# A change to a kernel

A Trainium2 kernel in Tile for eight cores. Each change is traced through the code before it is run; then its result is given, and at the end why.

## The kernel

This version passes the check below.

~~~python
import concourse.bass as bass
import concourse.tile as tile
from concourse import mybir
from concourse.libnrt import (
    PhysicalAddress,
    get_dma_mask_from_physical,
    logical_to_physical_core_id,
)
from concourse.kernels.custom_comms.operand import DstId, remote_transfer
dt = mybir.dt
AF = mybir.ActivationFunctionType
ALU = mybir.AluOpType
AX = mybir.AxisListType
F32, F32R, BF16, F16, I32 = dt.float32, dt.float32r, dt.bfloat16, dt.float16, dt.int32
NODE = 128
CHIP = [list(range(8))]
SHIFT = 70.0
TWO22 = 1.5 * 4194304.0
def input_shard_spec():
    b = ("core_a", "core_b")
    return {
        "L0_attn_x": (b, "hbm", None),
        "L0_c": (b, None),
        "L1_c": (b, None),
    }
def phys_ids(slot):
    return [logical_to_physical_core_id(lg, slot, trn_type="TRN2") for lg in range(NODE)]
def peer_of(arm, rank_of):
    phys = phys_ids(arm.node_id_4 & 1)
    me_l = phys.index(arm.pa.phys)
    me_r = me_l % 8
    to_r = rank_of(me_r)
    pd = phys[me_l - me_r + to_r]
    mask = get_dma_mask_from_physical(arm.pa.phys, pd)
    pa = PhysicalAddress.from_phys(pd)
    return me_r, DstId(rid=pa.rid, pnc=pa.pnc), mask
def p2p(tc, name, src, dst_of, rank_of, acquire, n_from, nsend=16):
    same = phys_ids(0) == phys_ids(1)
    with tc.collective(replica_groups=CHIP, shared_outs=[acquire], sems=1, stream=name) as cc:
        for arm in tc.SwitchCoreId([mybir.EngineType.Pool], n=NODE if same else 4 * NODE):
            me, to, mask = peer_of(arm, rank_of)
            eng = [e for e in range(16) if mask >> e & 1][:nsend]
            assert len(eng) == nsend, (me, mask)
            cc.remote_dma_fused([
                remote_transfer(
                    dst_ids=[to], dma_engine_mask=sum(1 << e for e in eng),
                    remote_sem=cc.sems[0].sem, src=src, dst=dst_of(me),
                )
            ])
            if n_from(me):
                cc.wait_inc(cc.sems[0], n_from(me) * nsend, acquire=[acquire])
def kernel(tc, ins, outs):
    nc = tc.nc
    V, S, G, T = nc.vector, nc.scalar, nc.gpsimd, nc.tensor
    out = outs[0]
    xin = ins["L0_attn_x"]
    PSUM = bass.MemoryType.PSUM
    NT = 8
    cp_cm = tc.tile_pool(name="const", bufs=1)
    cp = cp_cm.__enter__()
    l0_cm = tc.tile_pool(name="l0", bufs=1)
    l0 = l0_cm.__enter__()
    with tc.high_priority():
        warm = cp.tile([1, 1], F32, name="warm")
        V.memset(warm[:], 0.0)
        S.activation(warm[:], warm[:], AF.Tanh)
        idf = cp.tile([128, 128], F32, name="idf")
        V.memset(idf[:], 1.0)
        G.affine_select(out=idf[:], in_=idf[:], pattern=[[-1, 128]], compare_op=ALU.is_equal, fill=0.0, base=0, channel_multiplier=1)
        idb = cp.tile([128, 128], BF16, name="idb")
        V.tensor_copy(out=idb[:], in_=idf[:])
    xb = l0.tile([128, NT, 256], BF16, name="xb")
    for i in range(4):
        nc.sync.dma_start(out=xb[:, 2 * i:2 * i + 2, :], in_=xin[0, 256 * i:256 * (i + 1), :].rearrange("(t p) c -> p t c", p=128))
    c2 = l0.tile([2, 2, 128], BF16, name="c2")
    nc.scalar.dma_start(out=c2[0:2, 0, :], in_=ins["L0_c"][0, :].rearrange("(k p) -> k p", p=128))
    nc.scalar.dma_start(out=c2[0:2, 1, :], in_=ins["L1_c"][0, :].rearrange("(k p) -> k p", p=128))
    wm = [l0.tile([128, 2, 1536], BF16, name=f"wm{l}", tag="wm") for l in range(1)]
    for j in range(3):
        nc.scalar.dma_start(out=wm[0][:, :, 512 * j:512 * j + 512], in_=ins["L0_wmod"][:, 512 * j:512 * j + 512].rearrange("(k p) c -> p k c", p=128))
    wqk0 = l0.tile([128, 4, 256], BF16, name="wqk0")
    nc.gpsimd.dma_start(out=wqk0[:], in_=ins["L0_attn_W_qk"][:, :].rearrange("(t p) c -> p t c", p=128))
    brow = l0.tile([1, 2, 256], BF16, name="brow")
    nc.gpsimd.dma_start(out=brow[:, 0, :], in_=ins["L0_attn_b_qk"][256:512].unsqueeze(0))
    nc.gpsimd.dma_start(out=brow[:, 1, :], in_=ins["L0_attn_lepe_b"][:].unsqueeze(0))
    win = l0.tile([128, 2, 64], BF16, name="win")
    nc.gpsimd.dma_start(out=win[:], in_=ins["L0_ffn_Win"][:, :].rearrange("(k p) m -> p k m", p=128))
    rows = l0.tile([2, 128], BF16, name="rows")
    nc.gpsimd.dma_start(out=rows[:, :], in_=ins["L0_attn_b_qk"][0:256].rearrange("(k p) -> k p", p=128))
    lw = l0.tile([128, 2, 3], BF16, name="lw")
    nc.sync.dma_start(out=lw[:], in_=ins["L0_attn_lepe_w"][:, 0, :].rearrange("(k p) t -> p k t", p=128))
    r24 = l0.tile([24, 128], BF16, name="r24")
    for i, n in enumerate(("W1", "b1", "W2")):
        nc.sync.dma_start(out=r24[8 * i:8 * i + 8, :], in_=ins[f"L0_ffn_{n}"][:, :].rearrange("(j m) h -> j (m h)", m=8))
    w1d = l0.tile([128, 16], BF16, name="w1d")
    nc.sync.dma_start(out=w1d[0:64, :], in_=ins["L0_ffn_W1"][:, :])
    nc.sync.dma_start(out=w1d[64:128, :], in_=ins["L0_ffn_W1"][:, :])
    bin2 = l0.tile([128, 1], BF16, name="bin2")
    nc.sync.dma_start(out=bin2[0:64, :], in_=ins["L0_ffn_bin_"][:].rearrange("(p o) -> p o", o=1))
    nc.sync.dma_start(out=bin2[64:128, :], in_=ins["L0_ffn_bin_"][:].rearrange("(p o) -> p o", o=1))
    woutp = l0.tile([128, 256], BF16, name="woutp")
    b2p = l0.tile([128, 1], BF16, name="b2p")
    V.memset(woutp[:], 0.0)
    V.memset(b2p[:], 0.0)
    for c in range(4):
        nc.sync.dma_start(out=woutp[32 * c:32 * c + 16, :], in_=ins["L0_ffn_Wout"][16 * c:16 * c + 16, :])
        if c:
            nc.sync.dma_start(out=b2p[32 * c:32 * c + 16, :], in_=ins["L0_ffn_b2"][16 * c:16 * c + 16].rearrange("(p o) -> p o", o=1))
    V.memset(b2p[0:32, :], 1.0)
    nc.sync.dma_start(out=b2p[0:16, :], in_=ins["L0_ffn_b2"][0:16].rearrange("(p o) -> p o", o=1))
    nc.sync.dma_start(out=woutp[16:17, :], in_=ins["L0_ffn_bout"][:].unsqueeze(0))
    wgu = []
    wl1 = {}
    def late_loads():
        w = l0.tile([128, 2, 1536], BF16, name="wm1", tag="wm")
        nc.scalar.dma_start(out=w[:], in_=ins["L1_wmod"][:, :].rearrange("(k p) c -> p k c", p=128))
        wm.append(w)
        for n in ("q", "k", "v", "p"):
            w = l0.tile([128, 2, 256], BF16, name=f"w{n}")
            nc.scalar.dma_start(out=w[:], in_=ins[f"L1_attn_W{n}"][:, :].rearrange("(t p) c -> p t c", p=128))
            wl1[n] = w
        for i in range(2):
            n = ("gate", "up")[i]
            nc.scalar.dma_start(out=wgu[i][:, 0:5, :], in_=ins[f"L1_ffn_w_{n}"][0:640, :].rearrange("(t p) c -> p t c", p=128))
            nc.scalar.dma_start(out=wgu[i][0:64, 5, :], in_=ins[f"L1_ffn_w_{n}"][640:704, :])
        nc.scalar.dma_start(out=wdn[:], in_=ins["L1_ffn_w_down"][:, :].rearrange("(t p) c -> p t c", p=128))
    for n in ("gate", "up"):
        w = cp.tile([128, 6, 256], BF16, name=f"w{n}")
        V.memset(w[:, 5, :], 0.0)
        wgu.append(w)
    wdn = cp.tile([128, 2, 704], BF16, name="wdn")
    mask8 = cp.tile([128, 8], F32, name="mask8")
    V.memset(mask8[:], 1.0)
    G.affine_select(out=mask8[:], in_=mask8[:], pattern=[[-16, 8]], compare_op=ALU.is_ge, fill=0.0, base=0, channel_multiplier=1)
    G.affine_select(out=mask8[:], in_=mask8[:], pattern=[[16, 8]], compare_op=ALU.is_ge, fill=0.0, base=15, channel_multiplier=-1)
    ones = cp.tile([128, 128], F32, name="ones")
    V.memset(ones[:], 1.0)
    sel = cp.tile([128, 4, 32], F32, name="sel")
    V.memset(sel[:], 1.0)
    G.affine_select(out=sel[:], in_=sel[:], pattern=[[-32, 4], [0, 32]], compare_op=ALU.is_equal, fill=0.0, base=-16, channel_multiplier=1)
    nlo = cp.tile([128, 1], F32, name="nlo")
    V.memset(nlo[:], -1.0)
    G.affine_select(out=nlo[:], in_=nlo[:], pattern=[[0, 1]], compare_op=ALU.is_ge, fill=0.0, base=-64, channel_multiplier=1)
    nshift = cp.tile([128, 1], F32, name="nshift")
    V.memset(nshift[:], -SHIFT)
    par = cp.tile([128, 8, 2], F32, name="par")
    V.memset(par[:], 0.0)
    for i in range(8):
        V.memset(par[:, i, 1 - i % 2:2 - i % 2], 1.0)
    fl = cp.tile([128, 2], F32, name="fl")
    pid = nc.vector.partition_id()
    V.tensor_copy(out=fl[:], in_=par[:, bass.ds(pid, 1), :].rearrange("p a b -> p (a b)"))
    def rsqrt(out_ap, var_ap, pool, n):
        v = pool.tile([128, n], F32, name="rs_v")
        y = pool.tile([128, n], F32, name="rs_y")
        t = pool.tile([128, n], F32, name="rs_t")
        V.tensor_scalar(out=v[:], in0=var_ap, scalar1=1e-5, scalar2=None, op0=ALU.add)
        V.tensor_scalar(out=y[:].bitcast(I32), in0=v[:].bitcast(I32), scalar1=1, scalar2=None, op0=ALU.logical_shift_right)
        V.tensor_scalar(out=y[:].bitcast(I32), in0=y[:].bitcast(I32), scalar1=-1.0, scalar2=float(0x5F3759DF), op0=ALU.mult, op1=ALU.add)
        V.tensor_scalar(out=v[:], in0=v[:], scalar1=-0.5, scalar2=None, op0=ALU.mult)
        for it in range(3):
            V.tensor_tensor(out=t[:], in0=y[:], in1=y[:], op=ALU.mult)
            V.tensor_tensor(out=t[:], in0=t[:], in1=v[:], op=ALU.mult)
            V.scalar_tensor_tensor(out=out_ap if it == 2 else y[:], in0=t[:], scalar=1.5, in1=y[:], op0=ALU.add, op1=ALU.mult)
    def ln_params(views, pool, P=128):
        n = len(views)
        st = pool.tile([128, n, 6], F32, name="ln_st")
        mv = pool.tile([128, n, 2], F32, name="ln_mv")
        r = pool.tile([128, n], F32, name="ln_r")
        m = pool.tile([128, n], F32, name="ln_m")
        for i, x_ in enumerate(views):
            V.bn_stats(out=st[:, i, :], in_=x_)
            V.bn_aggr(out=mv[:, i, :], in_=st[:, i, :])
        rsqrt(r[:], mv[:, :, 1], pool, n)
        V.scalar_tensor_tensor(out=m[:], in0=mv[:, :, 0], scalar=-1.0, in1=r[:], op0=ALU.mult, op1=ALU.mult)
        return r, m
    def quant(pool, x_, o_, nb, post, aux=V):
        n = nb * 16
        xv = x_.rearrange("p (b k) -> p b k", k=16)
        am = pool.tile([128, nb], F32, name=f"q_am{nb}")
        V.tensor_reduce(out=am[:], in_=xv, axis=AX.X, op=ALU.max, apply_absolute_value=True)
        V.tensor_scalar(out=am[:], in0=am[:], scalar1=1.0 / 6.0, scalar2=1e-12, op0=ALU.mult, op1=ALU.max)
        inv = pool.tile([128, nb], F32, name=f"q_inv{nb}")
        V.reciprocal(out=inv[:], in_=am[:])
        xn = pool.tile([128, n], F32, name=f"q_xn{nb}", tag="q_xn")
        V.tensor_scalar(out=inv[:], in0=inv[:], scalar1=1.0 - 2.0 ** -23, scalar2=None, op0=ALU.mult)
        V.tensor_tensor(out=xn[:].rearrange("p (b k) -> p b k", k=16), in0=xv, in1=inv[:].unsqueeze(2).to_broadcast([128, nb, 16]), op=ALU.mult)
        mg = pool.tile([128, n], F32, name=f"q_mg{nb}", tag="q_mg")
        V.tensor_scalar(out=mg[:].bitcast(I32), in0=xn[:].bitcast(I32), scalar1=0x7F800000, scalar2=None, op0=ALU.bitwise_and)
        V.tensor_scalar(out=mg[:], in0=mg[:], scalar1=1.0, scalar2=TWO22, op0=ALU.max, op1=ALU.mult)
        aux.tensor_tensor(out=xn[:], in0=xn[:], in1=mg[:], op=ALU.add)
        aux.tensor_tensor(out=xn[:], in0=xn[:], in1=mg[:], op=ALU.subtract)
        if post != 1.0:
            V.tensor_scalar(out=am[:], in0=am[:], scalar1=post, scalar2=None, op0=ALU.mult)
        aux.tensor_tensor(out=o_.rearrange("p (b k) -> p b k", k=16), in0=xn[:].rearrange("p (b k) -> p b k", k=16), in1=am[:].unsqueeze(2).to_broadcast([128, nb, 16]), op=ALU.mult)
    def signclamp(pool, ap, n):
        a = pool.tile([128, n], F32, name=f"sc{n}")
        V.tensor_scalar(out=a[:], in0=ap, scalar1=-1.0, scalar2=None, op0=ALU.mult)
        V.tensor_tensor(out=a[:], in0=a[:], in1=ap, op=ALU.max)
        V.tensor_scalar(out=a[:], in0=a[:], scalar1=0.25, scalar2=None, op0=ALU.max)
        s = pool.tile([128, n], F32, name=f"ss{n}")
        V.tensor_scalar(out=s[:], in0=ap, scalar1=0.0, scalar2=2.0, op0=ALU.is_ge, op1=ALU.mult)
        V.scalar_tensor_tensor(out=ap, in0=s[:], scalar=-1.0, in1=a[:], op0=ALU.add, op1=ALU.mult)
    xres = cp.tile([128, NT, 256], F32, name="xres")
    KT = cp.tile([128, 4, 2048], F16, name="KT")
    VT = cp.tile([128, 16, 16, 17], F32, name="VT")
    G.memset(VT[:, :, :, 16:17], 1.0)
    modB = [cp.tile([128, 6, 256], F32, name=f"modB{l}") for l in range(2)]
    WqP = l0.tile([128, 2, 16, 2, 16], BF16, name="WqP")
    WkP = l0.tile([128, 2, 16, 2, 16], BF16, name="WkP")
    WvT = l0.tile([128, 2, 256], BF16, name="WvT")
    WpT = cp.tile([128, 4, 256], F32, name="WpT")
    QA = cp.tile([128, 4, 1024], F16, name="QA")
    QB = cp.tile([128, 4, 1024], F16, name="QB")
    nlor = cp.tile([128, 1], F32, name="nlor")
    V.tensor_reduce(out=nlor[:], in_=idf[:].rearrange("p (r u d) -> p r u d", u=2, d=16)[:, :, 1, :], axis=AX.XY, op=ALU.add, negate=True)
    w2_cm = tc.tile_pool(name="wk", bufs=2)
    wk = w2_cm.__enter__()
    ps_cm = tc.tile_pool(name="ps", bufs=2, space=PSUM)
    ps = ps_cm.__enter__()
    modC = []
    def modulation(l):
        pc = ps.tile([128, 512], F32, name="pA")
        pcb = pc[:].bitcast(BF16)
        T.transpose(pcb[:, 0:2], c2[0:2, l, :], idb[0:2, 0:2])
        sc = wk.tile([128, 2], F32, name="sc")
        V.tensor_copy(out=sc[:], in_=pcb[:, 0:2])
        th = wk.tile([128, 2], F32, name="th")
        S.activation(th[:], sc[:], AF.Tanh, scale=0.5)
        V.tensor_scalar(out=th[:], in0=th[:], scalar1=1.0, scalar2=0.5, op0=ALU.add, op1=ALU.mult)
        V.tensor_tensor(out=sc[:], in0=sc[:], in1=th[:], op=ALU.mult)
        hl = wk.tile([128, 2, 2], BF16, name="hl")
        V.tensor_copy(out=hl[:, 0, :], in_=sc[:])
        V.tensor_tensor(out=hl[:, 1, :], in0=sc[:], in1=hl[:, 0, :], op=ALU.subtract)
        rep = wk.tile([128, 2, 2, 128], BF16, name="rep")
        V.tensor_copy(out=rep[:], in_=hl[:].unsqueeze(3).to_broadcast([128, 2, 2, 128]))
        for j in range(3):
            pm = ps.tile([128, 512], F32, name="pA")
            n = 0
            for k in range(2):
                for h in range(2):
                    T.matmul(pm[:], rep[:, h, k, :], wm[l][:, k, 512 * j:512 * j + 512], start=(n == 0), stop=(n == 3))
                    n += 1
            S.copy(out=modB[l][:, 2 * j:2 * j + 2, :].rearrange("p a b -> p (a b)"), in_=pm[:])
        for i in (2, 5):
            signclamp(wk, modB[l][:, i, :], 256)
        for i in (1, 4):
            V.tensor_scalar(out=modB[l][:, i, :], in0=modB[l][:, i, :], scalar1=1.0, scalar2=None, op0=ALU.add)
        mc = cp.tile([128, 6, 2], F32, name=f"modC{l}")
        pm = ps.tile([128, 512], F32, name="pA")
        for i in range(6):
            for k in range(2):
                T.transpose(pm[:, 2 * i + k:2 * i + k + 1], modB[l][0:1, i, 128 * k:128 * k + 128], idf[0:1, 0:1])
        V.tensor_copy(out=mc[:].rearrange("p a b -> p (a b)"), in_=pm[:, 0:12])
        modC.append(mc)
    SA, CA, GA, SB, CB, GB = range(6)
    with tc.high_priority():
        modulation(0)
    def wtrans(dst_fn, src, nt, eng=None):
        for t in range(nt):
            for k in range(2):
                pw = ps.tile([128, 512], F32, name="pA")
                pwb = pw[:].bitcast(BF16)
                T.transpose(pwb[:, 0:128], src[:, t, 128 * k:128 * k + 128], idb[:])
                dst_fn(k, t, pwb[:, 0:128])
    WqkT = l0.tile([128, 2, 512], F32R, name="WqkT")
    wtrans(lambda k, t, p: V.tensor_copy(out=WqkT[:, k, 128 * t:128 * t + 128], in_=p), wqk0, 4)
    colC = cp.tile([128, 40], F32, name="colC")
    pr = ps.tile([128, 512], F32, name="pA")
    prb = pr[:].bitcast(BF16)
    T.transpose(prb[:, 0:2], rows[:], idb[0:2, 0:2])
    V.tensor_copy(out=colC[:, 0:2], in_=prb[:, 0:2])
    onesb = l0.tile([1, 128], BF16, name="onesb")
    V.memset(onesb[:], 1.0)
    onesr = l0.tile([1, 128], F32R, name="onesr")
    V.tensor_copy(out=onesr[:], in_=ones[0:1, :])
    lrow = l0.tile([1, 256], F32R, name="lrow")
    V.tensor_tensor(out=lrow[:], in0=brow[:, 1, :], in1=modB[0][0:1, GA, :], op=ALU.mult)
    lwf = l0.tile([128, 2, 3], F32, name="lwf")
    V.tensor_tensor(out=lwf[:], in0=lw[:], in1=modC[0][:, GA, :].unsqueeze(2).to_broadcast([128, 2, 3]), op=ALU.mult)
    cdg = l0.tile([128, 2, 3, 256], F32R, name="cdg")
    G.memset(cdg[:].bitcast(F32).rearrange("p a b c -> p (a b c)"), 0.0)
    for k in range(2):
        for t in range(3):
            V.tensor_scalar(out=cdg[:, k, t, 128 * k:128 * k + 128], in0=idf[:], scalar1=lwf[:, k, t:t + 1], scalar2=None, op0=ALU.mult)
    hT = l0.tile([128, 2, 1026], F32R, name="hT")
    xnr = l0.tile([128, NT, 2, 130], F32, name="xnr")
    V.memset(xnr[:, :, :, 128:130], 1.0)
    r0, m0 = ln_params([xb[:, t, :] for t in range(NT)], wk)
    for t in range(NT):
        V.tensor_scalar(out=xnr[:, t, :, 0:128], in0=xb[:, t, :].rearrange("p (k c) -> p k c", k=2), scalar1=r0[:, t:t + 1], scalar2=m0[:, t:t + 1], op0=ALU.mult, op1=ALU.add)
    def to_chan(dst, src_of, t4, mc, sh, sc_, off):
        for k in range(2):
            pt = ps.tile([128, 512], F32, name="pA")
            for j in range(4):
                T.transpose(pt[:, 128 * j:128 * j + 128], src_of(4 * t4 + j, k), idf[:])
            last = S.activation(dst[:, k, off + 512 * t4:off + 512 * t4 + 512], pt[:], AF.Identity, scale=mc[:, sc_, k:k + 1], bias=mc[:, sh, k:k + 1])
    for t4 in range(2):
        to_chan(hT, lambda t, k: xnr[:, t, k, 0:128], t4, modC[0], SA, CA, 1)
    late_loads()
    kv_ps = [ps.tile([128, 512], F32, name=f"pkv{k}", bufs=1) for k in range(2)]
    for t in range(NT):
        pk = ps.tile([128, 512], F32, name="pA")
        T.matmul(pk[:, 0:256], onesb[:], brow[:, 0, :], start=True, stop=False)
        for k in range(2):
            T.matmul(pk[:, 0:256], hT[:, k, 1 + 128 * t:129 + 128 * t], WqkT[:, k, 256:512], start=False, stop=(k == 1))
        e = wk.tile([128, 256], F32, name="ke", tag="au2")
        em = wk.tile([128, 256], F32, name="kem", tag="au")
        V.tensor_scalar(out=em[:], in0=pk[:, 0:256], scalar1=0.0, scalar2=None, op0=ALU.min)
        S.activation(e[:], em[:], AF.Exp)
        kf = wk.tile([128, 256], F32, name="kf")
        V.scalar_tensor_tensor(out=kf[:], in0=pk[:, 0:256], scalar=0.0, in1=e[:], op0=ALU.max, op1=ALU.add)
        for k in range(2):
            T.matmul(kv_ps[k][:, 0:130], kf[:, 128 * k:128 * k + 128], xnr[:, t, k, :], start=(t == 0), stop=(t == NT - 1))
    snd = l0.tile([128, 2, 132], F32, name="snd")
    for k in range(2):
        V.tensor_copy(out=snd[:, k, 0:130], in_=kv_ps[k][:, 0:130])
        V.tensor_copy(out=snd[:, k, 130:131], in_=hT[:, k, 1024:1025].bitcast(F32))
        V.tensor_copy(out=snd[:, k, 131:132], in_=hT[:, k, 1:2].bitcast(F32))
    rcv = cp.tile([128, 2, 132], F32, name="rcv")
    V.memset(rcv[:], 0.0)
    p2p(tc, "kv", snd[:].rearrange("p a b -> p (a b)"), lambda me: rcv[:].rearrange("p a b -> p (a b)"), lambda r: r ^ 1, rcv[:].rearrange("p a b -> p (a b)"), lambda me: 1)
    qT = l0.tile([128, 2, 1024], F32R, name="qT")
    for t4 in range(2):
        for m in range(2):
            pq = ps.tile([128, 512], F32, name="pA")
            for k in range(2):
                T.matmul(pq[:], WqkT[:, k, 128 * m:128 * m + 128], hT[:, k, 1 + 512 * t4:513 + 512 * t4], start=(k == 0), stop=(k == 1))
            em = wk.tile([128, 512], F32, name="qem", bufs=2)
            V.tensor_scalar(out=em[:], in0=pq[:], scalar1=colC[:, m:m + 1], scalar2=0.0, op0=ALU.add, op1=ALU.min)
            e = wk.tile([128, 512], F32, name="qe", bufs=2)
            S.activation(e[:], em[:], AF.Exp)
            r = wk.tile([128, 512], F32, name="qr", bufs=2)
            V.tensor_scalar(out=r[:], in0=pq[:], scalar1=colC[:, m:m + 1], scalar2=0.0, op0=ALU.add, op1=ALU.max)
            V.tensor_tensor(out=qT[:, m, 512 * t4:512 * t4 + 512], in0=r[:], in1=e[:], op=ALU.add)
    pr = ps.tile([128, 512], F32, name="pA")
    prb = pr[:].bitcast(BF16)
    T.transpose(prb[:, 0:24], r24[:], idb[0:24, 0:24])
    V.tensor_copy(out=colC[:, 16:40], in_=prb[:, 0:24])
    winD = l0.tile([128, 2, 2, 64], F32, name="winD")
    V.tensor_copy(out=winD[:], in_=win[:].unsqueeze(2).to_broadcast([128, 2, 2, 64]))
    m64 = wk.tile([128, 64], F32, name="m64")
    V.tensor_tensor(out=m64[:], in0=idf[:, 0:64], in1=idf[:, 64:128], op=ALU.add)
    Wex = l0.tile([128, 64, 16], F32R, name="Wex")
    V.tensor_tensor(out=Wex[:], in0=m64[:].unsqueeze(2).to_broadcast([128, 64, 16]), in1=w1d[:].unsqueeze(1).to_broadcast([128, 64, 16]), op=ALU.mult)
    Wct = l0.tile([128, 8, 32], F32, name="Wct")
    V.memset(Wct[:], 0.0)
    for j in range(8):
        o = 8 * (j % 2)
        V.tensor_scalar(out=Wct[:, j, o:o + 8], in0=mask8[:], scalar1=colC[:, 32 + j:33 + j], scalar2=None, op0=ALU.mult)
    binf = l0.tile([128, 1], F32, name="binf")
    V.tensor_copy(out=binf[:], in_=bin2[:])
    b2f = l0.tile([128, 1], F32, name="b2f")
    V.tensor_copy(out=b2f[:], in_=b2p[:])
    WoG = l0.tile([128, 256], F32, name="WoG")
    V.tensor_tensor(out=WoG[:], in0=woutp[:], in1=modB[0][:, GB, :], op=ALU.mult)
    modulation(1)
    def dup(w):
        def f(k, t, p):
            V.tensor_copy(out=w[:, k, 8 * t:8 * t + 8, :, :], in_=p.rearrange("p (r d) -> p r d", d=16).unsqueeze(2).to_broadcast([128, 8, 2, 16]))
        return f
    wtrans(dup(WqP), wl1["q"], 2)
    wtrans(dup(WkP), wl1["k"], 2)
    wtrans(lambda k, t, p: V.tensor_copy(out=WvT[:, k, 128 * t:128 * t + 128], in_=p), wl1["v"], 2)
    wpp = l0.tile([128, 2, 16, 32], BF16, name="wpp")
    V.memset(wpp[:], 0.0)
    for t in range(2):
        nc.sync.dma_start(out=wpp[:, t, 0, 16:17], in_=ins["L1_attn_bp"][128 * t:128 * t + 128].rearrange("(p o) -> p o", o=1))
        V.tensor_copy(out=wpp[:, t, :, 0:16], in_=wl1["p"][:, t, :].rearrange("p (r d) -> p r d", d=16))
    for t in range(2):
        for g in range(4):
            pw = ps.tile([128, 512], F32, name="pA")
            pwb = pw[:].bitcast(BF16)
            T.transpose(pwb[:, 0:128], wpp[:, t, 4 * g:4 * g + 4, :].rearrange("p a b -> p (a b)"), idb[:])
            V.tensor_tensor(out=WpT[:, g, 128 * t:128 * t + 128], in0=pwb[:, 0:128], in1=modB[1][:, GA, 128 * t:128 * t + 128], op=ALU.mult)
    kvs = l0.tile([128, 2, 130], F32, name="kvs")
    V.tensor_tensor(out=kvs[:], in0=snd[:, :, 0:130], in1=rcv[:, :, 0:130], op=ALU.add)
    for k in range(2):
        V.tensor_scalar(out=hT[:, k, 0:1], in0=rcv[:, k, 130:131], scalar1=fl[:, 0:1], scalar2=None, op0=ALU.mult)
        V.tensor_scalar(out=hT[:, k, 1025:1026], in0=rcv[:, k, 131:132], scalar1=fl[:, 1:2], scalar2=None, op0=ALU.mult)
    kvb = l0.tile([128, 2, 272], F32R, name="kvb")
    G.memset(kvb[:].bitcast(F32).rearrange("p a b -> p (a b)"), 0.0)
    for k in range(2):
        cs = slice(128 * k, 128 * k + 128)
        u = wk.tile([128, 128], F32, name="kvu")
        V.tensor_tensor(out=u[:], in0=kvs[:, k, 0:128], in1=modB[0][:, CA, cs], op=ALU.mult)
        u2 = wk.tile([128, 128], F32, name="kvu2")
        V.scalar_tensor_tensor(out=u2[:], in0=modB[0][:, SA, cs], scalar=kvs[:, k, 128:129], in1=u[:], op0=ALU.mult, op1=ALU.add)
        V.scalar_tensor_tensor(out=u[:], in0=u2[:], scalar=1.0 / 2048.0, in1=modB[0][:, GA, cs], op0=ALU.mult, op1=ALU.mult)
        V.tensor_tensor(out=kvb[:, k, cs].rearrange("p (a b) -> p a b", b=16), in0=u[:].rearrange("p (a b) -> p a b", b=16), in1=mask8[:].unsqueeze(2).to_broadcast([128, 8, 16]), op=ALU.mult)
        V.tensor_scalar(out=kvb[:, k, 256 + 8 * k:264 + 8 * k], in0=mask8[:], scalar1=kvs[:, k, 128:129], scalar2=1.0 / 2048.0, op0=ALU.mult, op1=ALU.mult)
    def l0_attn(t):
        pn = ps.tile([128, 512], F32, name="pA")
        pe = ps.tile([128, 512], F32, name="pB", bufs=3)
        for k in range(2):
            T.matmul(pn[:, 0:272], qT[:, k, 128 * t:128 * t + 128], kvb[:, k, :], start=(k == 0), stop=(k == 1))
        T.matmul(pe[:, 0:256], onesr[:], lrow[:], start=True, stop=False)
        for k in range(2):
            for s in range(3):
                T.matmul(pe[:, 0:256], hT[:, k, 128 * t + s:128 * t + s + 128], cdg[:, k, s, :], start=False, stop=(k == 1 and s == 2))
        zr = wk.tile([128, 16], F32, name="zr")
        V.tensor_scalar(out=zr[:], in0=pn[:, 256:272], scalar1=1e-6, scalar2=None, op0=ALU.add)
        V.reciprocal(out=zr[:], in_=zr[:])
        u = wk.tile([128, 256], F32, name="au")
        V.tensor_tensor(out=u[:].rearrange("p (h d) -> p h d", d=16), in0=pn[:, 0:256].rearrange("p (h d) -> p h d", d=16), in1=zr[:].unsqueeze(2).to_broadcast([128, 16, 16]), op=ALU.mult)
        u2 = wk.tile([128, 256], F32, name="au2")
        V.tensor_tensor(out=u2[:], in0=xb[:, t, :], in1=pe[:, 0:256], op=ALU.add)
        (G if t < 4 else V).tensor_tensor(out=xres[:, t, :], in0=u[:], in1=u2[:], op=ALU.add)
    def norm_tiles(dstt, views, pool):
        r, m = ln_params(views, pool)
        for i, x_ in enumerate(views):
            V.tensor_scalar(out=dstt[:, i, 0:256], in0=x_, scalar1=r[:, i:i + 1], scalar2=m[:, i:i + 1], op0=ALU.mult, op1=ALU.add)
    fT = l0.tile([128, 2, 1024], F32, name="fT", tag="xnr")
    def l0_ffn(t4):
        xn = wk.tile([128, 4, 256], F32, name="xn4", bufs=2)
        norm_tiles(xn, [xres[:, 4 * t4 + j, :] for j in range(4)], wk)
        to_chan(fT, lambda t, k, xn=xn: xn[:, t % 4, 128 * k:128 * k + 128], t4, modC[0], SB, CB, 0)
        p_s = ps.tile([128, 512], F32, name="pA")
        for k in range(2):
            T.matmul(p_s[:], winD[:, k, :, :].rearrange("p a b -> p (a b)"), fT[:, k, 512 * t4:512 * t4 + 512], start=(k == 0), stop=(k == 1))
        s2 = wk.tile([128, 512], F32, name="s2", tag="qem", bufs=2)
        V.tensor_scalar(out=s2[:], in0=p_s[:], scalar1=binf[:, 0:1], scalar2=None, op0=ALU.add)
        shi = wk.tile([128, 512], F32R, name="shi", tag="qe", bufs=2)
        V.tensor_copy(out=shi[:], in_=s2[:])
        shl = wk.tile([128, 512], F32R, name="shl", tag="qr", bufs=2)
        V.scalar_tensor_tensor(out=shl[:], in0=shi[:].bitcast(F32), scalar=nlo[:, 0:1], in1=s2[:], op0=ALU.mult, op1=ALU.add)
        pg = ps.tile([128, 512], F32, name=f"pkv{t4}", bufs=1)
        hid = []
        for ji, j in enumerate((0, 2, 4, 6, 1, 3, 5, 7)):
            px = ps.tile([128, 512], F32, name="pB", bufs=3)
            T.matmul(px[:], Wex[:, 8 * j:8 * j + 8, :].rearrange("p a b -> p (a b)"), shl[:], start=True, stop=True)
            hd = wk.tile([128, 512], F32, name="hid", bufs=4)
            if ji % 2 == 0:
                S.activation(hd[:], px[:], AF.Relu, bias=colC[:, 24 + j:25 + j])
            else:
                V.tensor_scalar(out=hd[:], in0=px[:], scalar1=colC[:, 24 + j:25 + j], scalar2=0.0, op0=ALU.add, op1=ALU.max)
            c = j // 2
            T.matmul(pg[32 * c:32 * c + 32, :], Wct[:, j, :], hd[:], start=(j % 2 == 0), stop=(j % 2 == 1), tile_position=(0, 32 * c), skip_group_check=True)
        gs = wk.tile([128, 512], F32, name="gs", bufs=1)
        V.tensor_scalar(out=gs[:], in0=pg[:], scalar1=b2f[:, 0:1], scalar2=None, op0=ALU.add)
        for j in range(4):
            t = 4 * t4 + j
            po = ps.tile([128, 512], F32, name="pA")
            T.matmul(po[:, 0:256], gs[:, 128 * j:128 * j + 128], WoG[:], start=True, stop=True)
            V.tensor_tensor(out=xres[:, t, :], in0=xres[:, t, :], in1=po[:, 0:256], op=ALU.add)
    h1 = l0.tile([128, 2, 2, 2, 512], F16, name="h1", tag="hT")
    h1o = l0.tile([128, 2, 2, 2, 512], F16, name="h1o", tag="qT")
    G.memset(h1o[:].rearrange("p a b c d -> p (a b c d)"), 0.0)
    def flat(ap):
        return ap.rearrange("p a b c -> p (a b c)")
    def hilo_cols(dst, t4, src_of):
        for k in range(2):
            pt = ps.tile([128, 512], F32, name="pA")
            for j in range(4):
                T.transpose(pt[:, 128 * j:128 * j + 128], src_of(4 * t4 + j, k), idf[:])
            sc_, sh = modC[1][:, CA, k:k + 1], modC[1][:, SA, k:k + 1]
            hf = KT[:, 2 * t4 + k, 0:1024].bitcast(F32)
            S.activation(hf, pt[:], AF.Identity, scale=sc_, bias=sh)
            S.activation(dst[:, t4, 0, k, :], pt[:], AF.Identity, scale=sc_, bias=sh)
            V.tensor_tensor(out=dst[:, t4, 1, k, :], in0=hf, in1=dst[:, t4, 0, k, :], op=ALU.subtract)
    def mm4(o, lhs_of, rhs_of):
        n = 0
        for e in range(2):
            for k in range(2):
                T.matmul(o, lhs_of(e, k), rhs_of(e, k), start=(n == 0), stop=(n == 3))
                n += 1
    def projq(t4):
        cs = slice(512 * t4, 512 * t4 + 512)
        for g in range(4):
            pq = ps.tile([128, 512], F32, name="pA")
            mm4(pq[:], lambda e, k: WqP[:, k, 4 * g:4 * g + 4, :, :].rearrange("p a b c -> p (a b c)"), lambda e, k: h1[:, t4, e, k, :])
            S.copy(out=QA[:, g, cs], in_=pq[:])
            V.tensor_tensor(out=QB[:, g, cs], in0=pq[:], in1=QA[:, g, cs], op=ALU.subtract)
    def projk(src, t4, off):
        cs = slice(off + 512 * t4, off + 512 * t4 + 512)
        for g in range(4):
            pq = ps.tile([128, 512], F32, name="pA")
            mm4(pq[:], lambda e, k: WkP[:, k, 4 * g:4 * g + 4, :, :].rearrange("p a b c -> p (a b c)"), lambda e, k: src[:, t4, e, k, :])
            khi = wk.tile([128, 512], F16, name="khi", tag="au2")
            (S.copy if g % 2 else V.tensor_copy)(out=khi[:], in_=pq[:])
            V.scalar_tensor_tensor(out=KT[:, g, cs], in0=khi[:], scalar=nlor[:, 0:1], in1=pq[:], op0=ALU.mult, op1=ALU.add)
    def projv(src, t, off):
        pv_ = ps.tile([128, 512], F32, name="pB", bufs=3)
        ts = slice(128 * (t % 4), 128 * (t % 4) + 128)
        mm4(pv_[:, 0:256], lambda e, k: src[:, t // 4, e, k, ts], lambda e, k: WvT[:, k, :])
        V.tensor_copy(out=VT[:, off + t, :, 0:16], in_=pv_[:, 0:256].rearrange("p (h d) -> p h d", d=16))
    for t4 in range(2):
        for j in range(4):
            l0_attn(4 * t4 + j)
        l0_ffn(t4)
        xn = wk.tile([128, 4, 256], F32, name="xn4", bufs=2)
        norm_tiles(xn, [xres[:, 4 * t4 + j, :] for j in range(4)], wk)
        hilo_cols(h1, t4, lambda t, k, xn=xn: xn[:, t % 4, 128 * k:128 * k + 128])
    p2p(tc, "h1", h1[:].rearrange("p a b c d -> p (a b c d)"), lambda me: h1o[:].rearrange("p a b c d -> p (a b c d)"), lambda r: r ^ 1, h1o[:].rearrange("p a b c d -> p (a b c d)"), lambda me: 1)
    for t4 in range(2):
        projq(t4)
        projk(h1, t4, 0)
    for t in range(NT):
        projv(h1, t, 0)
    for t4 in range(2):
        projk(h1o, t4, 1024)
    for t in range(NT):
        projv(h1o, t, 8)
    ps_cm.__exit__(None, None, None)
    w2_cm.__exit__(None, None, None)
    l0_cm.__exit__(None, None, None)
    CHUNKS = [(256 * i, 256) for i in range(4)]
    NQ = 256
    gp_cm = tc.tile_pool(name="gp", bufs=1)
    gp = gp_cm.__enter__()
    wgT = [gp.tile([128, 2, 704], F32R, name=f"wgT{i}") for i in range(2)]
    wdT = gp.tile([128, 6, 256], BF16, name="wdT")
    gath, oall = [], []
    for c, (q0, nq) in enumerate(CHUNKS):
        gt = gp.tile([128, 8, nq // 128, 256], BF16, name=f"gath{c}")
        gath.append(gt)
        oall.append(gp.tile([128, nq // 128, 256], BF16, name=f"oall{c}"))
    w3_cm = tc.tile_pool(name="w3", bufs=1)
    w3 = w3_cm.__enter__()
    def quant_weights(pM):
        for i in range(2):
            for t in range(0, 6, 2):
                q = w3.tile([128, 704], F32, name="wq")
                xf = w3.tile([128, 704], F32, name="th", bufs=2)
                G.tensor_copy(out=xf[:, 0:512], in_=wgu[i][:, t:t + 2, :].rearrange("p a b -> p (a b)"))
                quant(w3, xf[:, 0:512], q[:, 0:512], 32, 1.0)
                yield 2 if t or i else 5
                pw = pM.tile([128, 512], F32, name="pm")
                n = 256 if t < 4 else 192
                for k in range(2):
                    for u in range(2):
                        m = 128 if t + u < 5 else 64
                        T.transpose(pw[:, 256 * k + 128 * u:256 * k + 128 * u + m], q[0:m, 256 * u + 128 * k:256 * u + 128 * k + 128], idf[0:m, 0:m])
                V.tensor_copy(out=wgT[i][:, :, 128 * t:128 * t + n], in_=pw[:].rearrange("p (k c) -> p k c", k=2)[:, :, 0:n])
                yield 1
        for t in range(2):
            q = w3.tile([128, 704], F32, name="wq")
            xf = w3.tile([128, 704], F32, name="th", bufs=2)
            G.tensor_copy(out=xf[:], in_=wdn[:, t, :])
            quant(w3, xf[:], q[:], 44, 1.0)
            yield 4
            for j0 in range(0, 6, 3):
                pw = pM.tile([128, 512], F32, name="pm")
                for j in range(j0, j0 + 3):
                    n = 128 if j < 5 else 64
                    T.transpose(pw[0:n, 128 * (j - j0):128 * (j - j0) + 128], q[:, 128 * j:128 * j + n], idf[:])
                for j in range(j0, j0 + 3):
                    n = 128 if j < 5 else 64
                    V.tensor_tensor(out=wdT[0:n, j, 128 * t:128 * t + 128], in0=pw[0:n, 128 * (j - j0):128 * (j - j0) + 128], in1=modB[1][0:n, GB, 128 * t:128 * t + 128], op=ALU.mult)
                yield 2
    def outproj(c, j, pM):
        t = CHUNKS[c][0] // 128 + j
        po = pM.tile([128, 512], F32, name="pm")
        for g in range(4):
            T.matmul(po[:, 0:256], oT[c % 2][:, g, 128 * j:128 * j + 128], WpT[:, g, :], start=(g == 0), stop=(g == 3))
        V.tensor_tensor(out=xres[:, t, :], in0=xres[:, t, :], in1=po[:, 0:256], op=ALU.add)
    def ffn_norm(c, aff):
        t0 = CHUNKS[c][0] // 128
        r, m = ln_params([xres[:, t0 + j, :] for j in range(2)], w3)
        xqs = []
        for j in range(2):
            hb = w3.tile([128, 256], F32, name="hb", bufs=2)
            V.tensor_scalar(out=hb[:], in0=xres[:, t0 + j, :], scalar1=r[:, j:j + 1], scalar2=m[:, j:j + 1], op0=ALU.mult, op1=ALU.add)
            aff.tensor_tensor(out=hb[:], in0=hb[:], in1=modB[1][:, CB, :], op=ALU.mult)
            aff.tensor_tensor(out=hb[:], in0=hb[:], in1=modB[1][:, SB, :], op=ALU.add)
            xq = w3.tile([128, 256], F32, name="xq", bufs=2)
            quant(w3, hb[:], xq[:], 16, 1.0)
            xqs.append(xq)
        return xqs
    def ffn_xt(xq, pM, evac):
        xqT = w3.tile([128, 2, 128], F32R, name="xqT", bufs=2)
        pt = pM.tile([128, 512], F32, name="pm")
        for k in range(2):
            T.transpose(pt[:, 128 * k:128 * k + 128], xq[:, 128 * k:128 * k + 128], idf[:])
        evac(out=xqT[:].rearrange("p a b -> p (a b)"), in_=pt[:, 0:256])
        return xqT
    def ffn_gu(xqT, th, cs, pM):
        w = cs.stop - cs.start
        pg = pM.tile([128, 512], F32, name="pm")
        for i in range(2):
            for k in range(2):
                T.matmul(pg[:, 256 * i:256 * i + w], xqT[:, k, :], wgT[i][:, k, cs], start=(k == 0), stop=(k == 1), skip_group_check=True)
        S.activation(th[:, cs], pg[:, 0:w], AF.Tanh, scale=0.5)
        V.scalar_tensor_tensor(out=th[:, cs], in0=th[:, cs], scalar=1.0, in1=pg[:, 0:w], op0=ALU.add, op1=ALU.mult)
        V.scalar_tensor_tensor(out=th[:, cs], in0=th[:, cs], scalar=0.5, in1=pg[:, 256:256 + w], op0=ALU.mult, op1=ALU.mult)
    def ffn_ht(hq, pM, evac):
        pb = pM.tile([128, 512], F32, name="pm")
        pbb = pb[:].bitcast(BF16)
        hqT = w3.tile([128, 6, 128], BF16, name="hqT", bufs=2)
        for k in range(6):
            n = 128 if k < 5 else 64
            T.transpose(pbb[0:n, 128 * k:128 * k + 128], hq[:, 128 * k:128 * k + n], idb[:])
        evac(out=hqT[:, 0:5, :].rearrange("p a b -> p (a b)"), in_=pbb[:, 0:640])
        evac(out=hqT[0:64, 5, :], in_=pbb[0:64, 640:768])
        return hqT
    def ffn_down(c, j, hqT, pM):
        pd = pM.tile([128, 512], F32, name="pm")
        for k in range(6):
            n = 128 if k < 5 else 64
            T.matmul(pd[:, 0:256], hqT[0:n, k, :], wdT[0:n, k, :], start=(k == 0), stop=(k == 5))
        V.tensor_tensor(out=oall[c][:, j, :], in0=xres[:, CHUNKS[c][0] // 128 + j, :], in1=pd[:, 0:256], op=ALU.add)
    GU = [slice(0, 256), slice(256, 512), slice(512, 704)]
    def new_th():
        return w3.tile([128, 704], F32, name="th", bufs=2)
    def quant_h(th, aux=V):
        hq = w3.tile([128, 704], BF16, name="hq", bufs=2)
        quant(w3, th[:], hq[:], 44, 1.0, aux)
        return hq
    def exact_rows(c, pS, pM, eb):
        qlo = CHUNKS[c][0]
        Ss = [pS.tile([128, 1024], F32, name="Sp") for _ in range(2)]
        tp = pS.tile([128, 1024], F32, name="Sp")
        acc = pM.tile([128, 512], F32, name="pm")
        E = eb.tile([128, 1024], F32, name="E")
        ET = eb.tile([128, 1024], F32, name="E")
        kg = w3.tile([128, 1024], F32, name="kg")
        kg16 = kg[:].bitcast(F16)
        qg = w3.tile([128, 2, 128], F16, name="qg")
        for t in range(2):
            ot = w3.tile([128, 4, 4, 32], F32, name="otok")
            V.memset(ot[:].rearrange("p a b c -> p (a b c)"), 0.0)
            V.memset(ot[:, 0, 0, 16:17], 1.0)
            qs = slice(qlo + 128 * t, qlo + 128 * t + 128)
            with tc.For_i(0, 4) as g:
                V.tensor_copy(out=kg16, in_=KT[:, bass.ds(g, 1), :].rearrange("p a b -> p (a b)"))
                for qq in range(2):
                    V.tensor_copy(out=qg[:, qq, :], in_=(QA, QB)[qq][:, bass.ds(g, 1), qs].rearrange("p a b -> p (a b)"))
                for r in range(4):
                    rs = slice(32 * r, 32 * r + 32)
                    for kb in range(4):
                        for qq in range(2):
                            T.matmul(Ss[kb // 2][:, 512 * (kb % 2):512 * (kb % 2) + 512], qg[rs, qq, :], kg16[rs, 512 * kb:512 * kb + 512], start=(qq == 0), stop=(qq == 1), tile_position=(32 * r, 0), skip_group_check=True)
                    mx = w3.tile([128, 4], F32, name="fmx")
                    for f in range(2):
                        V.tensor_reduce(out=mx[:, f:f + 1], in_=Ss[f][:], axis=AX.X, op=ALU.max)
                    V.tensor_tensor(out=mx[:, 2:3], in0=mx[:, 0:1], in1=mx[:, 1:2], op=ALU.max)
                    V.tensor_scalar(out=mx[:, 3:4], in0=mx[:, 2:3], scalar1=-0.25, scalar2=None, op0=ALU.mult)
                    for f in range(2):
                        S.activation(E[:], Ss[f][:], AF.Exp, scale=0.25, bias=mx[:, 3:4])
                        for j in range(8):
                            T.transpose(tp[:, 128 * j:128 * j + 128], E[:, 128 * j:128 * j + 128], idf[:])
                        V.tensor_copy(out=ET[:], in_=tp[:])
                        for j in range(8):
                            kt = 8 * f + j
                            T.matmul(acc[:, 0:17], ET[:, 128 * j:128 * j + 128], VT[:, kt, bass.ds(4 * g + r, 1), :].rearrange("p a b -> p (a b)"), start=(kt == 0), stop=(kt == 15))
                    rr = w3.tile([128, 1], F32, name="frr")
                    V.reciprocal(out=rr[:], in_=acc[:, 16:17])
                    V.tensor_scalar(out=ot[:, bass.ds(g, 1), r, 0:16].rearrange("p a b -> p (a b)"), in0=acc[:, 0:16], scalar1=rr[:, 0:1], scalar2=None, op0=ALU.mult)
            for g in range(4):
                pt = acc
                T.transpose(pt[:, 0:128], ot[:, g, :, :].rearrange("p a b -> p (a b)"), idf[:])
                V.tensor_copy(out=oT[c % 2][:, g, 128 * t:128 * t + 128], in_=pt[:, 0:128])
    def check(c, pM):
        with tc.high_priority():
            k = chk[c % 2]
            bad = w3.tile([128, 3], F32, name="bad")
            V.tensor_reduce(out=bad[:, 0:1], in_=k[:, 0, :], axis=AX.X, op=ALU.max)
            V.tensor_reduce(out=bad[:, 1:2], in_=k[:, 1, :], axis=AX.X, op=ALU.min)
            V.tensor_scalar(out=bad[:, 0:1], in0=bad[:, 0:1], scalar1=1e30, scalar2=None, op0=ALU.is_gt)
            V.tensor_scalar(out=bad[:, 1:2], in0=bad[:, 1:2], scalar1=1e-35, scalar2=None, op0=ALU.is_lt)
            V.tensor_tensor(out=bad[:, 2:3], in0=bad[:, 0:1], in1=bad[:, 1:2], op=ALU.add)
            pf = pM.tile([128, 512], F32, name="pm")
            T.matmul(pf[0:1, 0:1], bad[:, 2:3], ones[:, 0:1], start=True, stop=True)
            flag = w3.tile([1, 1], I32, name="flag", bufs=2)
            V.tensor_copy(out=flag[:], in_=pf[0:1, 0:1])
        return flag
    def guard(c, flag):
        rv = nc.values_load(flag[0:1, 0:1], min_val=0, max_val=256)
        with tc.If(rv > 0):
            exact_rows(c, *pools)
    def ffn(c, pM, evac, aff):
        G.memset(gath[c][:], 0.0)
        if c < 3:
            flag = check(c, pM)
            yield 4
            guard(c, flag)
        for j in range(2):
            outproj(c, j, pM)
            yield 1
        xqs = ffn_norm(c, aff)
        yield 4
        tA = ffn_xt(xqs[0], pM, evac)
        yield 1
        thA = new_th()
        for i in range(2):
            ffn_gu(tA, thA, GU[i], pM)
            yield 2
        tB = ffn_xt(xqs[1], pM, evac)
        yield 1
        ffn_gu(tA, thA, GU[2], pM)
        yield 2
        hA = quant_h(thA)
        thB = new_th()
        for i in range(3):
            ffn_gu(tB, thB, GU[i], pM)
            yield 2
        hB = quant_h(thB)
        hTA = ffn_ht(hA, pM, evac)
        yield 1
        ffn_down(c, 0, hTA, pM)
        yield 3
        hTB = ffn_ht(hB, pM, evac)
        yield 1
        ffn_down(c, 1, hTB, pM)
        yield 1
        gather(c)
    def gather(c):
        q0, nq = CHUNKS[c]
        gt = gath[c]
        p2p(tc, f"out{c}", oall[c][:].rearrange("p a b -> p (a b)"), lambda me: gt[:, me, :, :].rearrange("p a b -> p (a b)"), lambda r: 0,
            gt[:].rearrange("p r a b -> p (r a b)"), lambda me: 8 if me == 0 else 0, nsend=8)
        ov = out[:, :, :].rearrange("b (h t p) c -> p b h t c", h=2, p=128)
        t0, nt = q0 // 128, nq // 128
        for r in range(8):
            nc.sync.dma_start(out=ov[:, r // 2, r % 2, t0:t0 + nt, :], in_=gt[:, r, :, :])
    oT = [w3.tile([128, 4, NQ], F32, name=f"oT{i}") for i in range(2)]
    chk = [w3.tile([128, 2, 4], F32, name=f"chk{i}") for i in range(2)]
    pools = []
    EPE, EACT = mybir.EngineType.PE, mybir.EngineType.Activation
    with tc.tile_pool(name="pS", bufs=3, space=PSUM) as pS, tc.tile_pool(name="pV", bufs=1, space=PSUM) as pV, \
            tc.tile_pool(name="pM", bufs=1, space=PSUM) as pM, tc.tile_pool(name="eb", bufs=6) as eb, \
            tc.manual_schedule(engines={EPE, EACT}):
        pools.extend([pS, pM, eb])
        PVt = pV.tile([128, 512], F32, name="PVt")
        V.memset(PVt[:], 0.0)
        def scores(c, g, kp):
            qs = slice(CHUNKS[c][0], CHUNKS[c][0] + NQ)
            Ss = [pS.tile([128, 1024], F32, name="Sp") for _ in range(2)]
            for i in range(2):
                kt = 2 * kp + i
                for qq in range(2):
                    for h in range(4):
                        o = 512 * (h % 2) + NQ * i
                        T.matmul(Ss[h // 2][:, o:o + NQ], KT[32 * h:32 * h + 32, g, 128 * kt:128 * kt + 128], (QA, QB)[qq][32 * h:32 * h + 32, g, qs], start=(qq == 0), stop=(qq == 1), tile_position=(32 * h, 0), skip_group_check=True)
            Es = []
            for f in range(2):
                E = eb.tile([128, 1024], F32, name="E")
                S.activation(E[:], Ss[f][:], AF.Exp, scale=0.25, bias=nshift[:, 0:1])
                Es.append(E)
            return Es
        def pv(c, g, kp, Es):
            for i in range(2):
                kt = 2 * kp + i
                for h in range(4):
                    o = 512 * (h % 2) + NQ * i
                    T.matmul(PVt[32 * h:32 * h + 17, 0:NQ], VT[:, kt, 4 * g + h, :], Es[h // 2][:, o:o + NQ], start=(kt == 0), stop=(kt == 15), tile_position=(0, 32 * h), skip_group_check=True)
        def fin(c, g):
            osb = w3.tile([128, NQ], F32, name="osb", bufs=2)
            S.copy(out=osb[:], in_=PVt[:, 0:NQ])
            rc = w3.tile([128, NQ], F32, name="rc", bufs=2)
            with tc.high_priority():
                V.tensor_scalar(out=rc[:], in0=osb[:], scalar1=1e-36, scalar2=None, op0=ALU.max)
                V.reciprocal(out=rc[:], in_=rc[:])
            yield 3
            Db = pM.tile([128, 512], F32, name="pm")
            T.matmul(Db[:, 0:NQ], sel[:].rearrange("p a b -> p (a b)"), rc[:], start=True, stop=True)
            with tc.high_priority():
                V.tensor_tensor(out=oT[c % 2][:, g, :], in0=osb[:], in1=Db[:, 0:NQ], op=ALU.mult)
                V.tensor_reduce(out=chk[c % 2][:, 0, g:g + 1], in_=Db[:, 0:NQ], axis=AX.X, op=ALU.max)
                V.tensor_reduce(out=chk[c % 2][:, 1, g:g + 1], in_=Db[:, 0:NQ], axis=AX.X, op=ALU.min)
        jobs = []
        def step():
            for job in list(jobs):
                job[1] -= 1
                if job[1] <= 0:
                    nxt = next(job[0], None)
                    if nxt is None:
                        jobs.remove(job)
                    else:
                        job[1] = nxt
        prev = None
        jobs.append([quant_weights(pM), 0])
        for c in range(4):
            for g in range(4):
                for kp in range(8):
                    Es = scores(c, g, kp)
                    step()
                    if prev is not None:
                        pv(*prev)
                        if prev[2] == 7:
                            jobs.append([fin(prev[0], prev[1]), 0])
                            if prev[1] == 3:
                                jobs.append([ffn(prev[0], pM, V.tensor_copy, G), 5])
                    prev = (c, g, kp, Es)
        while len(jobs) > 0:
            step()
        pv(*prev)
        for _ in fin(3, 3):
            pass
        guard(3, check(3, pM))
    with tc.tile_pool(name="pT", bufs=6, space=PSUM) as pT:
        G.memset(gath[3][:], 0.0)
        for j in range(2):
            outproj(3, j, pT)
        xqs = ffn_norm(3, V)
        for j in range(2):
            xqT = ffn_xt(xqs[j], pT, S.copy)
            th = new_th()
            hq = w3.tile([128, 704], BF16, name="hq", bufs=2)
            for cs in GU:
                ffn_gu(xqT, th, cs, pT)
                quant(w3, th[:, cs], hq[:, cs], (cs.stop - cs.start) // 16, 1.0)
            ffn_down(3, j, ffn_ht(hq, pT, S.copy), pT)
    gather(3)
    w3_cm.__exit__(None, None, None)
    gp_cm.__exit__(None, None, None)
    cp_cm.__exit__(None, None, None)
~~~

## The check

Each version is built for the chip and then run in the instruction-level simulator with its race detector on. The run must end, and the outputs must be finite and agree with the reference within bounds. A version can fail by a data race, a semaphore race, a deadlock, NaN or inf, wrong values, a read of memory that it has not written, or a refusal by the build. The simulator fills memory that was never written with NaN and refuses most reads of bytes that still belong to an earlier tile. Tile gives a tile its slot at its first write; tiles of one tag take their slots in the order in which the code first writes them, while other ready work may be reordered; a deadlock over slots is found when the kernel is built. The race detector takes semaphore waits and drains, with what follows from them, as order. Queue order serves between TensorE's matmuls and transposes, except in the row-tile case below; on another engine it does not order a compute instruction's write after an earlier compute instruction's read, whatever the distance. It also counts as data races, when nothing orders them, two engines on one PSUM bank and 32-partition quadrant, reads included; two matmuls from different row tiles of one tiling mode into one bank and quadrant; and two Pool instructions in which different Q7 cores both read or both write the same 16 partitions, the cores being counted from each operand's start partition. A wait on an engine's compute instruction covers its earlier compute instructions. Most reads of SBUF or PSUM bytes last written under another tensor's name are refused, padding included.

## Change 1, to the kernel above

~~~diff
--- before.py
+++ after.py
@@ -182,10 +182,10 @@
         V.tensor_scalar(out=am[:], in0=am[:], scalar1=1.0 / 6.0, scalar2=1e-12, op0=ALU.mult, op1=ALU.max)
         inv = pool.tile([128, nb], F32, name=f"q_inv{nb}")
         V.reciprocal(out=inv[:], in_=am[:])
-        xn = pool.tile([128, n], F32, name=f"q_xn{nb}", tag="q_xn")
+        xn = pool.tile([128, n], F32, name=f"q_xn{nb}", tag="q_xn", bufs=2)
         V.tensor_scalar(out=inv[:], in0=inv[:], scalar1=1.0 - 2.0 ** -23, scalar2=None, op0=ALU.mult)
         V.tensor_tensor(out=xn[:].rearrange("p (b k) -> p b k", k=16), in0=xv, in1=inv[:].unsqueeze(2).to_broadcast([128, nb, 16]), op=ALU.mult)
-        mg = pool.tile([128, n], F32, name=f"q_mg{nb}", tag="q_mg")
+        mg = pool.tile([128, n], F32, name=f"q_mg{nb}", tag="q_mg", bufs=2)
         V.tensor_scalar(out=mg[:].bitcast(I32), in0=xn[:].bitcast(I32), scalar1=0x7F800000, scalar2=None, op0=ALU.bitwise_and)
         V.tensor_scalar(out=mg[:], in0=mg[:], scalar1=1.0, scalar2=TWO22, op0=ALU.max, op1=ALU.mult)
         aux.tensor_tensor(out=xn[:], in0=xn[:], in1=mg[:], op=ALU.add)
@@ -205,7 +205,7 @@
     KT = cp.tile([128, 4, 2048], F16, name="KT")
     VT = cp.tile([128, 16, 16, 17], F32, name="VT")
     G.memset(VT[:, :, :, 16:17], 1.0)
-    modB = [cp.tile([128, 6, 256], F32, name=f"modB{l}") for l in range(2)]
+    modB = [(l0, cp)[l].tile([128, 6, 256], F32, name=f"modB{l}") for l in range(2)]
     WqP = l0.tile([128, 2, 16, 2, 16], BF16, name="WqP")
     WkP = l0.tile([128, 2, 16, 2, 16], BF16, name="WkP")
     WvT = l0.tile([128, 2, 256], BF16, name="WvT")
@@ -411,10 +411,11 @@
         for i, x_ in enumerate(views):
             V.tensor_scalar(out=dstt[:, i, 0:256], in0=x_, scalar1=r[:, i:i + 1], scalar2=m[:, i:i + 1], op0=ALU.mult, op1=ALU.add)
     fT = l0.tile([128, 2, 1024], F32, name="fT", tag="xnr")
-    def l0_ffn(t4):
+    def norm4(t4):
         xn = wk.tile([128, 4, 256], F32, name="xn4", bufs=2)
         norm_tiles(xn, [xres[:, 4 * t4 + j, :] for j in range(4)], wk)
-        to_chan(fT, lambda t, k, xn=xn: xn[:, t % 4, 128 * k:128 * k + 128], t4, modC[0], SB, CB, 0)
+        return lambda t, k: xn[:, t % 4, 128 * k:128 * k + 128]
+    def l0_ffn(t4):
         p_s = ps.tile([128, 512], F32, name="pA")
         for k in range(2):
             T.matmul(p_s[:], winD[:, k, :, :].rearrange("p a b -> p (a b)"), fT[:, k, 512 * t4:512 * t4 + 512], start=(k == 0), stop=(k == 1))
@@ -454,7 +455,7 @@
             for j in range(4):
                 T.transpose(pt[:, 128 * j:128 * j + 128], src_of(4 * t4 + j, k), idf[:])
             sc_, sh = modC[1][:, CA, k:k + 1], modC[1][:, SA, k:k + 1]
-            hf = KT[:, 2 * t4 + k, 0:1024].bitcast(F32)
+            hf = KT[:, 2 * t4 + k, 1024:2048].bitcast(F32)
             S.activation(hf, pt[:], AF.Identity, scale=sc_, bias=sh)
             S.activation(dst[:, t4, 0, k, :], pt[:], AF.Identity, scale=sc_, bias=sh)
             V.tensor_tensor(out=dst[:, t4, 1, k, :], in0=hf, in1=dst[:, t4, 0, k, :], op=ALU.subtract)
@@ -484,17 +485,25 @@
         ts = slice(128 * (t % 4), 128 * (t % 4) + 128)
         mm4(pv_[:, 0:256], lambda e, k: src[:, t // 4, e, k, ts], lambda e, k: WvT[:, k, :])
         V.tensor_copy(out=VT[:, off + t, :, 0:16], in_=pv_[:, 0:256].rearrange("p (h d) -> p h d", d=16))
-    for t4 in range(2):
-        for j in range(4):
-            l0_attn(4 * t4 + j)
-        l0_ffn(t4)
-        xn = wk.tile([128, 4, 256], F32, name="xn4", bufs=2)
-        norm_tiles(xn, [xres[:, 4 * t4 + j, :] for j in range(4)], wk)
-        hilo_cols(h1, t4, lambda t, k, xn=xn: xn[:, t % 4, 128 * k:128 * k + 128])
+    for t in range(4):
+        l0_attn(t)
+    a0 = norm4(0)
+    for t in range(4, 8):
+        l0_attn(t)
+    to_chan(fT, a0, 0, modC[0], SB, CB, 0)
+    a1 = norm4(1)
+    l0_ffn(0)
+    to_chan(fT, a1, 1, modC[0], SB, CB, 0)
+    b0 = norm4(0)
+    l0_ffn(1)
+    hilo_cols(h1, 0, b0)
+    b1 = norm4(1)
+    projq(0)
+    projk(h1, 0, 0)
+    hilo_cols(h1, 1, b1)
     p2p(tc, "h1", h1[:].rearrange("p a b c d -> p (a b c d)"), lambda me: h1o[:].rearrange("p a b c d -> p (a b c d)"), lambda r: r ^ 1, h1o[:].rearrange("p a b c d -> p (a b c d)"), lambda me: 1)
-    for t4 in range(2):
-        projq(t4)
-        projk(h1, t4, 0)
+    projq(1)
+    projk(h1, 1, 0)
     for t in range(NT):
         projv(h1, t, 0)
     for t4 in range(2):
@@ -773,8 +782,8 @@
         for c in range(4):
             for g in range(4):
                 for kp in range(8):
+                    step()
                     Es = scores(c, g, kp)
-                    step()
                     if prev is not None:
                         pv(*prev)
                         if prev[2] == 7:
@@ -793,14 +802,16 @@
         for j in range(2):
             outproj(3, j, pT)
         xqs = ffn_norm(3, V)
+        xqT = [ffn_xt(xqs[j], pT, S.copy) for j in range(2)]
+        th = [new_th() for j in range(2)]
+        hq = [w3.tile([128, 704], BF16, name="hq", bufs=2) for j in range(2)]
+        for cs in GU:
+            for j in range(2):
+                ffn_gu(xqT[j], th[j], cs, pT)
+            for j in range(2):
+                quant(w3, th[j][:, cs], hq[j][:, cs], (cs.stop - cs.start) // 16, 1.0)
         for j in range(2):
-            xqT = ffn_xt(xqs[j], pT, S.copy)
-            th = new_th()
-            hq = w3.tile([128, 704], BF16, name="hq", bufs=2)
-            for cs in GU:
-                ffn_gu(xqT, th, cs, pT)
-                quant(w3, th[:, cs], hq[:, cs], (cs.stop - cs.start) // 16, 1.0)
-            ffn_down(3, j, ffn_ht(hq, pT, S.copy), pT)
+            ffn_down(3, j, ffn_ht(hq[j], pT, S.copy), pT)
     gather(3)
     w3_cm.__exit__(None, None, None)
     gp_cm.__exit__(None, None, None)
~~~

### Trace

1. The diff, hunk by hunk:
 - `q_xn` and `q_mg` get `bufs=2` in `w3`.
 - `modB[0]` moves from `cp` to `l0`.
 - `l0_ffn` loses its norm and `to_chan` to a new `norm4` and its callers (tags `xn4`, `ln_*`, tensor `fT`).
 - The scratch `hf` moves to `KT[:, 2*t4+k, 1024:2048]`.
 - The layer-0 to layer-1 sequence is rewritten (`h1`, `fT`, `xres`, KT, QA/QB, PSUM tags `pA`, `pB`).
 - `step()` goes before `scores` in the region where PE and Activation are manually scheduled.
 - The tail interleaves j=0 and j=1 (`xqT`, `th`, `hq`, PSUM pool `pT`).

2. Space. `q_xn` and `q_mg` are at most 704·4 = 2816 B, so the second buffers add 5632 B to `w3`. `modB[0]` is 6·256·4 = 6144 B and leaves `cp`, which is live in that phase. The late phase changes by −512 B. In the early phase `cp` and `l0` are both open, so their sum is unchanged. Neither phase comes closer to the SBUF limit than before.

3. Does anything read `modB[0]` after `l0_cm.__exit__`? Its readers are `lrow`, `WoG`, the `kvb` loop and `modulation(0)`, whose products `modC[0]` and the rest are separate tiles. `outproj`, `ffn_norm` and `quant_weights` use only `WpT` and `modB[1]`. All `modB[0]` readers precede the exit.

4. Double-buffered `quant`. `xn` is written by `V.tensor_tensor(out=xn[:]...` before `mg` reads it, and each call covers exactly its own n columns, whether 512, 704, 256 or 192. Slots take the tag's largest size, 704. No column beyond n is read, so an older tenant's bytes are not exposed. `am` and `inv` remain single-buffered with all their users inside the call.

5. `norm4` and `xn4` with two slots. First writes are a0, a1, b0, b1.
 - b0 needs a0's release, and a0's last reader is `to_chan(fT, a0, 0, ...)`, traced earlier.
 - b1 needs a1's release, whose last reader is `to_chan(fT, a1, 1, ...)`, also earlier.
 - The returned lambda closes over the local `xn` of its own call, so a0 and a1 do not alias.

 No circular wait arises.

6. Does each norm see the right `xres`? a0 follows `l0_attn(0..3)`, before any FFN add. a1 follows `l0_attn(4..7)` and precedes `l0_ffn(1)`. b0 follows `l0_ffn(0)`, which adds `po` into tiles 0–3. b1 follows `l0_ffn(1)`. These are the same values as before. `l0_ffn(0)` reads `fT[:, k, 0:512]`, filled by the a0 call; `l0_ffn(1)` reads 512:1024, filled by the a1 call.

7. `h1` shares the single `hT` slot (8192 B into 8208 B). Could its first write wait on something behind it? That write is now in `hilo_cols(h1, 0, b0)`, after all eight `l0_attn` calls, the last readers of `hT`. The old order wrote `h1` while tiles 4–7 had yet to read `hT`; that relied on the `pe` matmuls getting through on three `pB` slots and two `au2` slots. The new order needs no such overtaking. `h1o` waits for `qT`, whose last reader is `l0_attn(7)`; the memset is traced earlier, but Pool may run the adds for `t < 4` first, as it is outside manual scheduling. `fT` takes the `xnr` slot, last read by the kv matmuls.

8. PSUM in that phase. `pA` users follow in code order: `pn` tiles, `to_chan`, FFN, `hilo_cols(0)`, `projq(0)`, `projk(0)`, `hilo_cols(1)`. Each tile is evacuated by V or S without needing a later `pA` tile. The two copies out of `pq` in `projq` are chained by `QA`, which V reads. `pg` keeps banks `pkv0` and `pkv1`, free after `snd`. Nothing here waits on a slot that only later work would free.

9. The scratch in KT. The range 1024:2048 of F16 is 512 F32, matching `pt[:]`, at byte offset 2048 within the group row, so it is 4-byte aligned. Trip t4=0 uses groups 0 and 1; t4=1 uses groups 2 and 3. Now `projk(h1, 0, 0)` writes `KT[:, g, 0:512]` for all g before `hilo_cols(h1, 1, b1)`. With the old range, the second `hilo_cols` would have overwritten groups 2 and 3 of those keys; with the new one it does not. Later `projk(h1o, t4, 1024)` overwrites all of 1024:2048 for every g, so no scratch survives. V reads `hf` before V writes there, and Tile tracks this within one tensor.

10. Early projection. `projq(0)` and `projk(h1, 0, 0)` read only `src[:, 0, e, k, :]`, both e written by `hilo_cols(h1, 0, b0)`. The send of all of `h1` follows `hilo_cols(h1, 1, b1)`. `khi` under `au2` is 512·2 = 1024 B, equal to 256·4, and comes after the attention's uses. All sent bytes are written first.

11. `step()` first. Iteration 0 runs only `quant_weights` up to its first yield: Pool and V work, no PE. A `fin` job appended after `pv` at iteration i is stepped at i+1, so `S.copy(out=osb[:], in_=PVt...)` still precedes the `pv` of the next group's kp=0, which has `start=True`. Four steps later the counts are unchanged: `Db` at the fourth step, `check` at the fifth. Thus `chk` column 3 is written before `check` reads it.

12. Can PE and ACT block each other in the new order? At iteration i PE has job matmuls, `scores(i)`, `pv(i−1)`; ACT has job activations, then two Exps. A Tanh needs only job matmuls placed before `scores(i)`. `scores(i)` needs `pS` slots freed by Exps of i−1, which are earlier on ACT. `pv(i−1)` needs those same Exps. `pm` has one slot, but its evacuations on V depend on earlier PE work. In the guarded block, live E tiles are the two in `prev` plus E and ET: four of six, where the old place had six of six. `pS` supplies its three tiles once the Exps of i−1 end. Every wait points backwards.

13. The tail. `xqT`, `th`, `hq`, `xq` and `hqT` each have two slots and exactly two tiles of chunk 3. Writes alternate j=0, j=1 per slice. Does j=1's first `th` write need a release that comes later? Its slot's previous tenant is from chunk 2, consumed by `quant_h`, so no. GU covers 0–256, 256–512 and 512–704, so `hq[j]` is complete before `ffn_ht`. `pT` has six banks, with each `pg` consumed by its own `ffn_gu`. `gather(3)` still follows both `ffn_down` calls.

14. Engines and operands. No Pool instruction with a new operand appears, and no DMA or semaphore is added. Matmul tile positions are untouched, so row-tile sharing of banks is as before; same-bank access by two engines is serialised by dependencies on each tensor. The PSUM page of the Trainium skill asks for a semaphore guard by bank and quadrant, and moving `step()` adds no second live tile to a bank.

15. Weighing. No fault was found. The riskiest new access is the `hf` scratch alongside keys already written; it closes with the range 1024:2048 and the later `projk(h1o, t4, 1024)`. Next is the manual order, closed by step 12. The forecast is that the check passes, with residual doubt over slot order in the build.

Verdict before the run: it passes the check (chance of passing: 88 in 100).

### Result

The version passed the check.

## Why change 1 passed

A near version produced NaN or inf:

~~~text
concourse.bass_interp.WorkerFailure: Worker process crashed during simulation: 1 (exit code 1), 2 (exit code 1), 3 (exit code 1), 4 (exit code 1), 5 (exit code 1), 6 (exit code 1), 7 (exit code 1), 8 (exit code 1)
Worker 1 raised bass_rust.NonfiniteError: the PE array's copy of I-4170's weights has 56 nan elements, 1.3671875%
(The other workers' errors are in this exception's `raised`, and on stderr.)
~~~

From that version to this one:

~~~diff
--- before.py
+++ after.py
@@ -456,5 +456,5 @@
                 T.transpose(pt[:, 128 * j:128 * j + 128], src_of(4 * t4 + j, k), idf[:])
             sc_, sh = modC[1][:, CA, k:k + 1], modC[1][:, SA, k:k + 1]
-            hf = KT[:, 2 * t4 + k, 0:1024].bitcast(F32)
+            hf = KT[:, 2 * t4 + k, 1024:2048].bitcast(F32)
             S.activation(hf, pt[:], AF.Identity, scale=sc_, bias=sh)
             S.activation(dst[:, t4, 0, k, :], pt[:], AF.Identity, scale=sc_, bias=sh)
~~~

The tightest place is the F32 scratch inside `KT`. The change puts `projk(h1, 0, 0)` ahead of `hilo_cols(h1, 1, b1)`, so columns 0 to 511 of all four groups already hold keys when the second `hilo_cols` runs. Its scratch is `KT[:, 2 * t4 + k, ...]`, groups 2 and 3 for `t4=1`.

With `hf = KT[:, 2 * t4 + k, 1024:2048].bitcast(F32)` the scratch lies in the half that `projk(h1o, t4, 1024)` fills later, for every `g`, in two pieces of 512.

The near version kept `0:1024`. There the second `hilo_cols` overwrites finished keys in groups 2 and 3. `projk(h1, 1, 0)` rewrites only 512 to 1023, so columns 0 to 511 keep halves of F32 words that are then read as F16. A low half whose five F16 exponent bits are all ones is a NaN or an infinity. `scores` loads `KT[32 * h:32 * h + 32, g, ...]` as the matmul's stationary operand, which fits the message: the PE array's weights have 56 NaN elements. 56 elements at 1.3671875% make a total of 4096, the size of one such 32 by 128 operand. The message names no buffer, but the scratch range is the only line that differs from the version that passed. Tile orders these writes, so the near version has no race, only wrong bytes.

On a chip. No chip run of this version is shown, and a pass in the simulator leaves that open.

The trace in hindsight. The forecast was right. Step 9 decided it: it named the keys in groups 2 and 3 that the old range would overwrite and closed the point with the new range and the later `projk`.

Step 12 is right in its count, "four of six, where the old place had six of six". At the new place `prev` holds two E tiles and `exact_rows` adds two, which is four; at the old place the fresh `Es` adds two more, six. Those counts hold, and its "`pS` supplies its three tiles once the Exps of i−1 end" is also right, so no word there is false.

The pass settles the doubt over slot order in the build.

To carry over. When a reordering moves a final write ahead of a stage that borrows part of the same tensor as scratch, check that the scratch range is wholly rewritten after its last use, and that it covers nothing already final.
